# A change to a kernel

A Trainium2 kernel in raw Bass. Each change is traced through the code before it is run; then its result is given, and at the end why.

## The inputs

From the reference program:

~~~python
kernel_name = 'mk_gnn_resnorm_d2_gnn_r8_408538'
_drawn_inputs = setup_inputs
def setup_inputs(seed: int=0):
    np.random.seed(seed)
    _w = jnp.asarray
    def _rec_inputs():
        import jax
        import jax.numpy as jnp
        _gk = jax.random.key(seed)
        x = -0.000202 + 1 * jax.random.normal(jax.random.fold_in(_gk, 1), (12500, 128), jnp.float32)
        src = jax.random.randint(jax.random.fold_in(_gk, 2), (200000,), 0, 12500, jnp.int32)
        dst = jnp.minimum((12500 * jax.random.uniform(jax.random.fold_in(_gk, 3), (200000,)) ** 2.0).astype(jnp.int32), 99999)
        _o = jnp.argsort(dst, stable=True)
        src = src[_o]
        dst = dst[_o]
        return (x, src, dst)
    x, src, dst = _rec_inputs()
    def _L0_gnn_setup():
        import jax, jax.numpy as jnp
        import numpy as np
        N_NODES = 6250
        N_EDGES = 100000
        D = 128
        L = 3
        key = jax.random.key(seed)
        ks = jax.random.split(key, 8)
        h = jax.random.normal(ks[0], (N_NODES, D), dtype=jnp.float32)
        src = jax.random.randint(ks[1], (N_EDGES,), 0, N_NODES, dtype=jnp.int32)
        dst = jax.random.randint(ks[2], (N_EDGES,), 0, N_NODES, dtype=jnp.int32)
        w_scale = 0.05
        W1 = jax.random.normal(ks[3], (L, D, D), dtype=jnp.float32) * w_scale
        b1 = jnp.zeros((L, D), dtype=jnp.float32)
        W2 = jax.random.normal(ks[4], (L, D, D), dtype=jnp.float32) * w_scale
        b2 = jnp.zeros((L, D), dtype=jnp.float32)
        eps = jnp.zeros((L,), dtype=jnp.float32)
        return {'h': h, 'src': src, 'dst': dst, 'W1': W1, 'b1': b1, 'W2': W2, 'b2': b2, 'eps': eps}
    _L0_gnn_all = _L0_gnn_setup()
    _L0_gnn_in = {k: v for k, v in _L0_gnn_all.items() if k in ('W1', 'b1', 'W2', 'b2', 'eps')}
    del _L0_gnn_all
    def _L1_gnn_setup():
        import jax, jax.numpy as jnp
        import numpy as np
        N_NODES = 2500
        N_EDGES = 80000
        CHANNEL = 128
        LEAKY_ALPHA = 0.2
        key = jax.random.key(seed)
        k_h, k_w, k_a, k_s, k_d = jax.random.split(key, 5)
        C = CHANNEL
        h = jax.random.normal(k_h, (N_NODES, C), dtype=jnp.float32)
        w = jax.random.normal(k_w, (2 * C, C), dtype=jnp.float32) * np.sqrt(2.0 / (3 * C))
        a = jax.random.normal(k_a, (C, 1), dtype=jnp.float32) * np.sqrt(2.0 / (C + 1))
        src = jax.random.randint(k_s, (N_EDGES,), 0, N_NODES, dtype=jnp.int32)
        dst = jax.random.randint(k_d, (N_EDGES,), 0, N_NODES, dtype=jnp.int32)
        return {'h': h, 'w': w, 'a': a, 'src': src, 'dst': dst}
    _L1_gnn_all = _L1_gnn_setup()
    _L1_gnn_in = {k: v for k, v in _L1_gnn_all.items() if k in ('w', 'a')}
    del _L1_gnn_all
    return {'x': x, 'src': src, 'dst': dst, 'L0_gnn_W1': _L0_gnn_in['W1'], 'L0_gnn_b1': _L0_gnn_in['b1'], 'L0_gnn_W2': _L0_gnn_in['W2'], 'L0_gnn_b2': _L0_gnn_in['b2'], 'L0_gnn_eps': _L0_gnn_in['eps'], 'L1_gnn_w': _L1_gnn_in['w'], 'L1_gnn_a': _L1_gnn_in['a']}
def setup_inputs(seed=0):
    import zlib
    import numpy as np
    out = dict(_drawn_inputs(seed))
    spreads = {'L0_gnn_b1': (0.0, 0.1), 'L0_gnn_b2': (0.0, 0.1), 'L0_gnn_eps': (0.0, 2.0)}
    factors = {'L1_gnn_w': 4.339, 'L1_gnn_a': 4.181}
    for name, (base, spread) in spreads.items():
        noise = np.random.default_rng([zlib.crc32(name.encode()), seed]).standard_normal(out[name].shape)
        drawn = base * np.exp(spread * noise) if base else spread * noise
        out[name] = jnp.asarray(drawn.astype(out[name].dtype))
    for name, factor in factors.items():
        out[name] = (out[name] * factor).astype(out[name].dtype)
    return out
~~~

## The kernel

This version passes the check below. Parts that the changes do not touch are left out, as marked.

~~~python
from contextlib import ExitStack
import numpy as np
import concourse.bass as bass
from concourse import mybir
from concourse.alu_op_type import AluOpType as ALU
f32 = mybir.dt.float32
bf16 = mybir.dt.bfloat16
i32 = mybir.dt.int32
i16 = mybir.dt.int16
ACT = mybir.ActivationFunctionType
AX = mybir.AxisListType.X
PE_E, DVE_E, SP_E = mybir.EngineType.PE, mybir.EngineType.DVE, mybir.EngineType.SP
P = 128
D = 128
N = 12500
E = 200000
LAYERS = 3
C = 4
W = C * P
CHUNKS = -(-N // P)
NPAD = CHUNKS * P
BLOCKS = -(-CHUNKS // C)
LAST = BLOCKS - 1
C_LAST = CHUNKS - LAST * C
N_LAST = N - (CHUNKS - 1) * P
WINS = CHUNKS
ROWS = -(-E // P)
TPI = 16
HALF = TPI // 2
T = -(-(ROWS + WINS - 1) // TPI) * TPI
TURNS = T // TPI
GROUPS = T // HALF
RG = -(-T // P)
QROWS = RG * P
QPAD = QROWS * P
QUAD = 4
QUADS = TPI // QUAD
PAIRS = TPI // 2
BANKS = 4
PW = D + 1
ROW = PW + D
NEG_SLOPE = 0.2
LN_EPS = 1e-5
EP = 125
EC = E // EP
PP, PC = 112, 116
HI = CHUNKS
LAYER_A, LAYER_B = LAYERS, LAYERS + 1
LOOKED = (0, 1, 2, 3, 4, 5)
FETCHED = (6, 7)
HOT_POOL = (1, 4, 7)
HOT_ACT = (0, 2, 3, 5, 6)
LOOKS = len(LOOKED)
FETCHES = len(FETCHED)
assert LOOKED + FETCHED == tuple(range(HALF))
AHEAD = 8
LAP = AHEAD * HALF
RING = 2 * TPI
LAPS = T // LAP
# ... lines 60 to 62 left out
    def __init__(self, eng, sem):
        self.eng, self.sem, self.base, self.k, self.outer = eng, sem, 0, 0, []
    def add(self, ins):
        ins.then_inc(self.sem, 1)
        self.k += 1
    def wait(self):
        self.eng.wait_ge(self.sem, self.base + self.k)
    def enter(self, turn, per_turn):
        self.outer.append((self.base, self.k, per_turn))
        self.base, self.k = self.base + self.k + turn * per_turn, 0
    def leave(self, turns):
        base, k, per_turn = self.outer.pop()
        assert self.k == per_turn, f"a turn adds {self.k}, not {per_turn}"
        self.base, self.k = base, k + turns * per_turn
def gnn(nc, x, src, dst, w1, b1, w2, b2, eps, w, a, out):
    ctx = ExitStack()
    with ctx:
        def sb(name, shape, dt):
            return ctx.enter_context(nc.sbuf_tensor(name, shape, dt))
        def sem(name):
            return ctx.enter_context(nc.semaphore(name))
        def sems(name, n):
            return [sem(f"{name}{i}") for i in range(n)]
        ds = bass.ds
        edge_src = nc.dram_tensor("edge_src", (QROWS, P), i32).ap()
        edge_dst = nc.dram_tensor("edge_dst", (QROWS, P), i32).ap()
        rel_rows = nc.dram_tensor("rel_rows", (QROWS, P), i16).ap()
        lo_rows = nc.dram_tensor("lo_rows", (QROWS, P), i16).ap()
        tile_info = nc.dram_tensor("tile_info", (RG, P), i32).ap()
        table_g = nc.dram_tensor("table_g", (NPAD, D), f32).ap()
        table_p = nc.dram_tensor("table_p", (NPAD, ROW), f32).ap()
        table_r = nc.dram_tensor("table_r", (NPAD, 1), f32).ap()
        x1_of = nc.dram_tensor("x1_of", (QROWS, P, D), f32).ap()
        agg = sb("agg", [P, CHUNKS * D], f32)
        big = sb("big", [P, CHUNKS * PW], f32)
        q_rows = big[:, :]
        def per_tile(at, dt=f32):
            return big[:, at:at + QROWS].bitcast(dt).rearrange("p (r e) -> p r e", r=RG)
        def per_tile16(at):
            return big[:, at:at + QROWS // 2].bitcast(i16).rearrange("p (r e) -> p r e", r=RG)
        g_dst = per_tile(0, i32)
# ... lines 104 to 141 left out
        rel_t = exp_rel[:, 2, TPI:TPI + T]
        rel_neg_t = exp_rel[:, 3, TPI:TPI + T]
        exp_rel_4 = exp_rel[:, :, :].rearrange("p (k b) t -> p k b t", k=2)
        rows = sb("rows", [P, TPI * ROW], f32)
        slots = rows[:, :].rearrange("p (t f) -> p t f", t=TPI)
        ring = rows[:, 0:RING * D].rearrange("p (t f) -> p t f", t=RING)
        hot = sb("hot", [P, HALF, P], f32)
        idx_now = sb("idx_now", [P, LAP], i32)
        tile_win = sb("tile_win", [1, QROWS], i32)
        work = sb("work", [P, 13 * W + 3 * C * ROW], f32)
        z_t = work[:, 0:2 * W].rearrange("p (s w) -> p s w", s=2)
        g_rows = work[:, 2 * W:4 * W].rearrange("p (s c d) -> p s c d", s=2, c=C)
        hid = work[:, 4 * W:6 * W].rearrange("p (s w) -> p s w", s=2)
        y = work[:, 6 * W:8 * W].rearrange("p (s c d) -> p s c d", s=2, c=C)
        x_in = work[:, 8 * W:11 * W].rearrange("p (s c d) -> p s c d", s=3, c=C)
        x1_t = work[:, 11 * W:13 * W].rearrange("p (s w) -> p s w", s=2)
        p_rows = work[:, 13 * W:13 * W + 3 * C * ROW].rearrange("p (s c f) -> p s c f", s=3, c=C)
        norm = work[:, 13 * W:16 * W].rearrange("p (s c d) -> p s c d", s=3, c=C)
        hot_t = work[:, 0:QUADS * W].rearrange("p (q e) -> p q e", q=QUADS)
        rel_row = work[:, 4 * W:4 * W + HALF * P].bitcast(i16).rearrange("p (h e) -> p h e", h=2)
        pos = work[:, 13 * W:13 * W + BANKS * 2 * PW].rearrange("p (s k d) -> p s k d", s=BANKS, k=2)
        den_hot = work[:, 8 * W:8 * W + 8 * 2 * P].rearrange("p (s h n) -> p s h n", s=8, h=2)
        stats = sb("stats", [P, 2, C, 6], f32)
        mean_var = sb("mean_var", [P, 3, C, 2], f32)
        std = sb("std", [P, 3, C], f32)
        ln_eps = sb("ln_eps", [P, 1], f32)
        rstd = sb("rstd", [P, 3, C], f32)
        shift = sb("shift", [P, 3, C], f32)
        ident = sb("ident", [P, P], f32)
# ... lines 171 to 180 left out
        def piece(n):
            taken[0] += n
            assert taken[0] <= 13 * W + 3 * C * ROW
            return work[:, taken[0] - n:taken[0]]
        ones = piece(P)
        before = piece(P)
# ... lines 187 to 230 left out
        psum = ctx.enter_context(nc.psum_tensor("psum", [P, 8, W], f32))
# ... lines 232 to 277 left out
        free = sem("free")
        row_in = sems("row_in", TPI)
        hot_ready = sem("hot_ready")
        rows_used = sem("rows_used")
# ... lines 282 to 289 left out
        agg_set = sem("agg_set")
# ... lines 291 to 294 left out
        x1_done = sem("x1_done")
        x1_kept = sem("x1_kept")
        x1_flipped = sem("x1_flipped")
        x1_taken = sem("x1_taken")
        pq_done = sem("pq_done")
        p_taken = sem("p_taken")
        q_taken = sem("q_taken")
        p_stored = sems("p_stored", 3)
        kept = sems("kept", 2)
        rel_in = sems("rel_in", 2)
        hot_t_ready = sem("hot_t_ready")
        pos_ready = sem("pos_ready")
        score_ready = sem("score_ready")
        masked = sem("masked")
        exp_made = sem("exp_made")
# ... lines 310 to 336 left out
        CONSTS = 10
        WEIGHTS = 10
        DEN_AFTER_PAIR = {3: 0, 4: 1, 5: 2, 6: 3}
        DEN_AFTER_QUAD = {0: (0, 1), 1: (2, 3)}
        USED = RING
        def stand_alone(eng):
            eng.sem_inc(passed, 1)
        def load_windows(first, engine, n=HALF):
            _, values = nc.values_load_multi_w_load_instructions(
                tile_win[0:1, ds(first, n)], engines=(engine,), min_val=0, max_val=WINS - 1,
                skip_runtime_bounds_check_because="a tile's window, by its making")
            return list(values)
        def n_chunks(b):
            return C_LAST if b == LAST else C
        def agg_chunk(c):
            return agg[:, c * D:(c + 1) * D]
        def agg_block(b):
            return agg[:, b * W:b * W + n_chunks(b) * D]
        def by_chunk(ap, n):
            return ap.rearrange("p (c d) -> p c d", c=n)
        def x_rows(ap, b):
            if b != LAST:
                return [(slice(0, P), slice(0, C), ap[b * W:(b + 1) * W, :].rearrange("(c p) d -> p c d", p=P))]
            n0 = LAST * W
            n1 = n0 + (C_LAST - 1) * P
            return [(slice(0, P), slice(0, C_LAST - 1), ap[n0:n1, :].rearrange("(c p) d -> p c d", p=P)),
                    (slice(0, N_LAST), slice(C_LAST - 1, C_LAST), ap[n1:N, :].rearrange("(c p) d -> p c d", c=1))]
        def table_block(table, b):
            n = n_chunks(b)
            return table[b * W:b * W + n * P, :].rearrange("(c p) f -> p c f", p=P)
        def uses(b, k):
            return b // k
        def x_parts(b):
            return 2 if b == LAST else 1
        def gathers(no, turn):
            return 16 * (no * TURNS + turn + 1)
        def pairs(no, lap):
            return 32 * (no * (T // RING) + lap + 1)
        def laps(no, lap):
            return 16 * (no * LAPS + lap + 1)
        def flip(eng, bank, rows_in, n):
            for c in range(n):
                ins = eng.transpose(bank[:, c * P:(c + 1) * P], rows_in(c), ident[:, :])
            return ins
        block = ctx.enter_context(nc.Block())
        @block.sync
        def _(sp):
# ... lines 384 to 390 left out
            sp.dma_start(given_dst[0:EP - 1, EC:EC + 1], dst[EC:E].rearrange("(p e) -> p e", e=EC)[:, 0:1],
                         allow_slow_non_contiguous=True).then_inc(given_in, 16)
            for ours, pad in ((edge_src, pad_src), (edge_dst, pad_dst)):
                sp.dma_start(ours.rearrange(flat)[E:QPAD].rearrange("(p e) -> p e", p=PP),
# ... lines 395 to 399 left out
            sp.dma_start(last_i[:, :], edge_dst[:, P - 1:P].rearrange("(r p) o -> p (r o)", p=P),
                         allow_slow_non_contiguous=True).then_inc(last_in, 16)
            sp.wait_ge(info_taken, 1)
            sp.dma_start(tile_info, info_t[0:RG, :]).then_inc(info_out, 16)
            sp.wait_ge(info_out, 16)
            sp.dma_start(tile_win[:, :], tile_info.rearrange("r p -> (r p)").rearrange("(o t) -> o t", o=1)).then_inc(info_in, 16)
            def stage(lane, group):
                sp.dma_start(idx_now[:, lane * HALF:(lane + 1) * HALF], src_t[:, ds(group * HALF, HALF)]).then_inc(staged[lane], 16)
            def stage_first():
                for lane in range(AHEAD):
                    stage(lane, lane)
            def stage_ahead(no):
                with sp.Fori(0, LAPS - 1) as i:
                    for lane in range(AHEAD):
                        sp.wait_ge(rows_used, USED + no * T + i * LAP + (lane + 1) * HALF)
                        stage(lane, (i + 1) * AHEAD + lane)
                for lane in range(AHEAD):
                    sp.wait_ge(rows_used, USED + no * T + (LAPS - 1) * LAP + (lane + 1) * HALF)
                    stage(lane, lane)
            def keep_half(turn, h):
                for q in range(2 * h, 2 * h + 2):
                    for j in range(q * QUAD, (q + 1) * QUAD):
                        sp.wait_ge(row_in[j], gathers(LAYER_A, turn))
                    sp.dma_start(x1_of[ds(turn * TPI + q * QUAD, QUAD), :, :].rearrange("r e d -> e r d"),
                                 slots[:, q * QUAD:(q + 1) * QUAD, PW:ROW]).then_inc(kept[h], 16)
            def release(group_turn, h):
                sp.wait_ge(kept[h], 32 * (group_turn + 1))
                stand_alone(sp)
                sp.wait_ge(rows_used, USED + LAYER_A * T + group_turn * TPI + (h + 1) * HALF)
                sp.sem_inc(free, 1)
            def stage_and_keep():
                sp.sem_inc(free, 2)
                with sp.Fori(0, LAPS - 1) as i:
                    for lane in range(AHEAD):
                        turn, h = i * (AHEAD // 2) + lane // 2, lane % 2
                        keep_half(turn, h)
                        stage(lane, (i + 1) * AHEAD + lane)
                        release(turn, h)
                for lane in range(AHEAD):
                    turn, h = (LAPS - 1) * (AHEAD // 2) + lane // 2, lane % 2
                    keep_half(turn, h)
                    if lane < AHEAD - 2:
                        release(turn, h)
            def store_g(stage_no, b):
                s = b % 2
                sp.wait_ge(g_rows_done, stage_no * BLOCKS + b + 1)
                sp.dma_start(table_block(table_g, b), g_rows[:, s, 0:n_chunks(b), :]).then_inc(table_out[s], 16)
            def load_x(b):
                for p, c, rows_of_x in x_rows(x, b):
                    sp.dma_start(x_in[p, b % 3, c, :], rows_of_x).then_inc(x_loaded[b % 3], 16)
            sp.wait_ge(g_taken, QUADS)
            stage_first()
            sp.wait_ge(g_ready, 2)
# ... lines 453 to 467 left out
                    load_x(k + 3)
                if k >= 2:
                    b = k - 2
                    sp.wait_ge(p_taken, b + 1)
                    sp.dma_start(table_block(table_p, b), p_rows[:, b % 3, 0:n_chunks(b), :]).then_inc(p_stored[b % 3], 16)
            stage_and_keep()
            for h in range(2):
                sp.wait_ge(kept[h], 32 * TURNS)
            sp.wait_ge(rows_used, USED + LAYER_B * T)
            def load_quad(q, turn):
                sp.dma_start(slots[:, q * QUAD:(q + 1) * QUAD, 0:D],
                             x1_of[ds(turn * TPI + q * QUAD, QUAD), :, :].rearrange("r e d -> e r d")).then_inc(x1_in[q], 16)
            for q in range(QUADS):
                load_quad(q, 0)
            sp.wait_ge(rden_taken, 1)
            sp.dma_start(table_r.rearrange("(h p) o -> h (p o)", p=P), rden_rows).then_inc(rden_out, 16)
            with sp.Fori(0, TURNS - 1) as i:
                for q in range(QUADS):
                    sp.wait_ge(rows_used, USED + LAYER_B * T + i * TPI + (q + 1) * QUAD)
                    stand_alone(sp)
                    load_quad(q, i + 1)
# ... lines 489 to 495 left out
        def _(pool):
# ... lines 497 to 514 left out
            with pool.If(pool.value_load(unordered[0:1, 0:1], min_val=0, max_val=E) > 0):
# ... lines 516 to 523 left out
                pool.sem_inc(regrouped, 1)
            def gather_edges(table, to, landed):
                for r in range(RG):
                    pool.indirect_dma_start(out=to[:, r, :], out_offset=None, in_=table,
                                            in_offset=bass.IndirectOffsetOnAxis(ap=row_i[:, r:r + 1], axis=0)) \
                        .then_inc(landed, 16)
            pool.wait_ge(pairs_ready, 1)
            gather_edges(edge_src, g_src, src_in)
            gather_edges(edge_dst, g_dst, dst_in)
            def gather(lane, j, table, wide):
                at = lane * HALF + j
                if wide == D:
                    to, landed = ring[:, at % RING, :], row_in[at % RING // 2]
                else:
                    to, landed = slots[:, at % TPI, 0:wide], row_in[at % TPI]
                pool.indirect_dma_start(out=to, out_offset=None, in_=table,
                                        in_offset=bass.IndirectOffsetOnAxis(ap=idx_now[:, at:at + 1], axis=0)) \
                    .then_inc(landed, 16)
            def gather_rows(no, table, wide):
                with pool.Fori(0, LAPS) as i:
                    for lane in range(AHEAD):
                        pool.wait_ge(staged[lane], laps(no, i))
                        if no == LAYER_A:
                            pool.wait_ge(free, i * AHEAD + lane + 1)
                            stand_alone(pool)
                        for j in range(HALF):
                            if no != LAYER_A and j % QUAD == 0:
                                pool.wait_ge(rows_used, USED - RING + no * T + i * LAP + lane * HALF + j + QUAD)
                                stand_alone(pool)
                            gather(lane, j, table, wide)
            gather_rows(0, x, D)
            for l in range(1, LAYERS):
                for s in range(2):
                    pool.wait_ge(table_out[s], 16 * l * len(range(s, BLOCKS, 2)))
                gather_rows(l, table_g, D)
            for k in range(BLOCKS + 1):
# ... lines 560 to 566 left out
                if k >= 1:
                    b = k - 1
                    n = n_chunks(b)
                    pool.wait_ge(x1_done, b + 1)
                    pool.tensor_copy(by_chunk(agg_block(b), n), p_rows[:, b % 3, 0:n, PW:ROW]).then_inc(x1_kept, 1)
            for s in range(3):
                pool.wait_ge(p_stored[s], 16 * len(range(s, BLOCKS, 3)))
            gather_rows(LAYER_A, table_p, ROW)
            def weigh_half(turn, h):
                pool.wait_ge(weight_ready, 2 * turn + h + 1)
                for j in HOT_POOL:
                    t = h * HALF + j
                    pool.wait_ge(rows_used, USED - HALF + LAYER_B * T + turn * TPI + t + 1)
                    stand_alone(pool)
                    pool.tensor_scalar(hot[:, j, :], iota_f[:, :], scalars[:, h, 1, 0, j:j + 1], scalars[:, h, 0, 0, j:j + 1],
                                       ALU.is_equal, ALU.mult).then_inc(hot_pool, 1)
            def fetch_half(group, h):
                pool.wait_ge(idx_ready, group + 1)
                stand_alone(pool)
                for k, j in enumerate(FETCHED):
                    pool.indirect_dma_start(out=rden_ones[:, h, 0, j:j + 1], out_offset=None, in_=table_r,
                                            in_offset=bass.IndirectOffsetOnAxis(ap=idx_now[:, h * FETCHES + k:h * FETCHES + k + 1], axis=0)) \
                        .then_inc(rden_in[h * FETCHES + k], 16)
# ... lines 590 to 599 left out
        def _(act):
# ... lines 601 to 603 left out
            act.dma_start(w_pq[:, :].rearrange("p (h c) -> p h c", h=2)[:, :, 0:D],
                          w.rearrange("(h f) c -> f h c", h=2)).then_inc(const_in, 16)
            def row_of(of, l):
                return of[l, :].rearrange("(o d) -> o d", o=1).to_broadcast([P, D])
            act.dma_start(w1_s[:, :], w1[0, :, :]).then_inc(weights_in, 16)
            act.dma_start(w2_s[:, :], w2[LAYERS - 1, :, :]).then_inc(weights_in, 16)
            act.dma_start(b1_s[:, :], b1[0, :].rearrange("(p o) -> p o", o=1)).then_inc(weights_in, 16)
            act.dma_start(b2_last[:, :], row_of(b2, LAYERS - 1)).then_inc(weights_in, 16)
            act.dma_start(w1_next, w1[1:LAYERS, :, :].rearrange("l f d -> f l d")).then_inc(weights_in, 16)
            act.dma_start(w2_first, w2[0:LAYERS - 1, :, :].rearrange("l f d -> f l d")).then_inc(weights_in, 16)
            for l in range(LAYERS - 1):
                act.dma_start(b1_wide[:, l, :], row_of(b1, l + 1)).then_inc(weights_in, 16)
                act.dma_start(b2_col[:, l:l + 1], b2[l, :].rearrange("(p o) -> p o", o=1)).then_inc(weights_in, 16)
            X_PARTS, PART = 4, -(-(CHUNKS - 1) // 4)
# ... lines 618 to 634 left out
            def take_z(k):
                act.wait_ge(z_flipped, k + 1)
                if k >= 2:
                    act.wait_ge(up_done, k - 1)
                n = n_chunks(k)
                act.activation(z_t[:, k % 2, 0:n * P], ps[k % 2][:, 0:n * P], ACT.Copy).then_inc(z_taken, 1)
            def relu(stage_no, k, bank, ready, bias):
                act.wait_ge(ready, stage_no * BLOCKS + k + 1)
                if k >= 2:
                    act.wait_ge(down_done, stage_no * BLOCKS + k - 1)
                n = n_chunks(k)
                if bias:
                    ins = act.activation(hid[:, k % 2, 0:n * P], bank[:, 0:n * P], ACT.Relu, bias=b1_s[:, :])
                else:
                    ins = act.activation(hid[:, k % 2, 0:n * P], bank[:, 0:n * P], ACT.Relu)
                ins.then_inc(hid_done, 1)
            def deviation(m, s, n):
                act.wait_ge(var_ready, m + 1)
                act.activation(std[:, s, 0:n], mean_var[:, s, 0:n, 1], ACT.Sqrt, bias=ln_eps[:, :]).then_inc(std_ready, 1)
# ... lines 654 to 660 left out
            for k in range(BLOCKS + 2):
# ... lines 662 to 672 left out
                if k >= 2:
                    act.wait_ge(pq_done, b + 1)
                    act.activation(p_rows[:, b % 3, 0:n, 0:PW], psum[:, 4:4 + n, 0:PW], ACT.Copy).then_inc(p_taken, 1)
            act.sem_inc(pos_ready, BANKS)
            def load_rel(h, turn):
                act.dma_start(rel_row[:, h, :], rel_rows[ds(turn * TPI + h * HALF, HALF), :]
                              .rearrange("(o g) e -> o (g e)", o=1).to_broadcast([P, HALF * P])).then_inc(rel_in[h], 16)
            def exponentials(i):
                act.wait_ge(masked, i + 1)
                act.activation(exp_now[:, :], masked_s[:, :], ACT.Exp).then_inc(exp_made, 1)
                act.wait_ge(exp_made, i + 1)
                act.activation(exp_ps, exp_now[:, :], ACT.Copy).then_inc(exp_ready, 1)
                act.activation(exp_neg[:, ds(i * TPI, TPI)], exp_now[:, :], ACT.Copy, scale=-1.0)
                act.activation(exp_t[:, ds(i * TPI, TPI)], exp_now[:, :], ACT.Copy).then_inc(exp_kept, 1)
            def score_turn(i, last):
                exponentials(i)
                for j in range(PAIRS):
                    if not last and j % (PAIRS // 2) == 1:
                        h = j // (PAIRS // 2)
                        act.wait_ge(hot_t_ready, i * QUADS + 2 * h + 2)
                        load_rel(h, i + 1)
                    if j % 2 == 0:
                        act.wait_ge(score_ready, i * QUADS + j // 2 + 1)
                    act.wait_ge(rows_used, USED + LAYER_A * T + i * TPI + 2 * j + 2)
                    of = by_chunk(ps[j % BANKS][:, 0:2 * PW], 2)
                    act.activation(pos[:, j % BANKS, :, 0:D], of[:, :, 0:D], ACT.Relu)
                    act.activation(pos[:, j % BANKS, :, D:PW], of[:, :, D:PW], ACT.Copy).then_inc(pos_ready, 1)
# ... lines 700 to 708 left out
            def load_lo(s, group):
                act.dma_start(lo_row[:, s, 0:LOOKS * P], lo_rows[ds(group * HALF, LOOKS), :]
                              .rearrange("(o g) e -> o (g e)", o=1).to_broadcast([P, LOOKS * P])).then_inc(lo_in[s], 16)
# ... lines 712 to 717 left out
                def distance(n):
                    j = HOT_ACT[n]
                    act.wait_ge(hot_act, len(HOT_ACT) * (group + 2) + max(n - 1, 0))
                    act.activation(away[:, n % 2, :], iota_f[:, :], ACT.Abs, bias=scalars[:, h, 1, 1, j:j + 1]).then_inc(away_ready, 1)
                def weigh(n):
                    j = HOT_ACT[n]
                    t = h * HALF + j
                    act.wait_ge(away_ready, len(HOT_ACT) * group + n + 1)
                    act.wait_ge(rows_used, USED - HALF + LAYER_B * T + turn * TPI + t + 1)
                    act.activation(hot[:, j, :], away[:, n % 2, :], ACT.Relu, bias=scalars[:, h, 0, 0, j:j + 1],
                                   scale=scalars[:, h, 0, 1, j:j + 1]).then_inc(hot_act, 1)
# ... lines 729 to 764 left out
        def _(pe):
# ... lines 766 to 781 left out
            for l in range(LAYERS - 1):
                pe.transpose(ps[5][:, l * P:(l + 1) * P], w2_first[:, l, :], ident[:, :]).then_inc(w2_flipped, 1)
            pe.wait_ge(counted, 1)
            for r in range(RG):
                ins = pe.matmul(ps[0][:, 0:WINS], ones[:, :], below[:, r, :], start=(r == 0), stop=(r == RG - 1))
            ins.then_inc(summed_b, 1)
            pe.wait_ge(info_ready, 1)
            pe.transpose(ps[4][:, 0:P], info, ident[:, :]).then_inc(info_flipped, 1)
            pe.wait_ge(b2_ready, 1)
            for l in range(LAYERS - 1):
                pe.wait_ge(w2_taken, l + 1)
                pe.matmul(ps[6][:, l * D:(l + 1) * D], w2_flat[:, l, :], w1_next[:, l, :], start=True, stop=True)
                pe.matmul(ps[7][:, l * D:(l + 1) * D], b2_wide[:, l, :], w1_next[:, l, :], start=True,
                          stop=True).then_inc(w21_done, 1)
            def flip_edges(no, of):
                for q in range(QUADS):
                    m = no * QUADS + q
                    if m >= BANKS:
                        pe.wait_ge(g_taken, m - BANKS + 1)
                    for r in range(4 * q, min(4 * q + 4, RG)):
                        ins = pe.transpose(ps[m % BANKS][:, (r - 4 * q) * P:(r - 4 * q + 1) * P], of[:, r, :], ident[:, :])
                    ins.then_inc(g_flipped, 1)
# ... lines 804 to 806 left out
            flip_edges(1, g_rel)
            pe.wait_ge(g_taken, 2 * QUADS)
            def row_of(t, wide):
                return slots[:, t, 0:wide]
            def sum_tiles(no):
                with pe.Fori(0, T // RING) as i:
                    for t in range(RING):
                        q = (t % HALF) // QUAD
                        if t % QUAD == 0:
                            pe.wait_ge(added[q * QUAD + QUAD - 1], no * GROUPS + i * (RING // HALF) + t // HALF + 1)
                            pe.wait_ge(hot_ready, no * 2 * GROUPS + i * (RING // QUAD) + t // QUAD + 1)
                        if t % 2 == 0:
                            pe.wait_ge(row_in[t // 2], pairs(no, i))
                        ins = pe.matmul(ps[q][:, (t % QUAD) * D:(t % QUAD + 1) * D], hot[:, t % HALF, :], ring[:, t, :], start=True, stop=True)
                        if t % QUAD == QUAD - 1:
                            ins.then_inc(rows_used, QUAD)
                pe.wait_ge(added[HALF - 1], (no + 1) * GROUPS + 1)
            def flip_z(stage_no, k, bank):
                n = n_chunks(k)
                flip(pe, bank, lambda c: agg_chunk(k * C + c), n).then_inc(z_flipped, 1)
            def down(stage_no, k, bank, weight):
                n = n_chunks(k)
                pe.wait_ge(hid_done, stage_no * BLOCKS + k + 1)
                for c in range(n):
                    ins = pe.matmul(bank[:, c * D:(c + 1) * D], hid[:, k % 2, c * P:(c + 1) * P], weight, start=True, stop=True)
                ins.then_inc(down_done, 1)
            sum_tiles(0)
            pe.wait_ge(w21_taken, LAYERS - 1)
            for k in range(BLOCKS + 2):
# ... lines 836 to 839 left out
                if 1 <= k <= BLOCKS:
# ... lines 841 to 844 left out
                    n = n_chunks(b)
                    pe.matmul(ps[2 + b % 2][:, 0:n * P], w1_s[:, :], z_t[:, b % 2, 0:n * P], start=True, stop=True).then_inc(up_done, 1)
                if k >= 2:
                    b = k - 2
# ... lines 849 to 865 left out
            for k in range(BLOCKS + 2):
# ... lines 867 to 870 left out
                if k >= 2:
# ... lines 872 to 874 left out
                    if b >= 1:
                        pe.wait_ge(x1_taken, b)
                    flip(pe, ps[2], lambda c: p_rows[:, b % 3, c, PW:ROW], n).then_inc(x1_flipped, 1)
                if k < BLOCKS:
                    if k >= 2:
# ... lines 880 to 892 left out
            pe.wait_ge(q_taken, BLOCKS)
            def add_den(i, q):
                pe.wait_ge(den_hot_ready, i * QUADS + q + 1)
                for t in range(q * QUAD, (q + 1) * QUAD):
                    ins = pe.matmul(den_ps, den_hot[:, t % 8, 1, :], den_hot[:, t % 8, 0, 0:HI], start=False, stop=False)
                ins.then_inc(den_added, QUAD)
            pe.wait_ge(info_in, 16)
            pe.matmul(den_ps, zeros[:, :], zeros[:, 0:HI], start=True, stop=False)
            with pe.Fori(0, TURNS) as i:
                for h in range(2):
                    windows = load_windows(i * TPI + h * HALF, PE_E)
                    for j in range(h * PAIRS // 2, (h + 1) * PAIRS // 2):
                        pe.wait_ge(pos_ready, i * PAIRS + j + 1)
                        if j % 2 == 0:
                            pe.wait_ge(hot_t_ready, i * QUADS + j // 2 + 1)
                        for k in range(2):
                            t = 2 * j + k
                            sums = ps[j % BANKS][:, k * PW:(k + 1) * PW]
                            pe.matmul(sums, hot_t[:, t // QUAD, (t % QUAD) * P:(t % QUAD + 1) * P],
                                      q_rows[:, ds(windows[t - h * HALF] * PW, PW)], start=True, stop=False)
                            pe.wait_ge(row_in[t], gathers(LAYER_A, i))
                            ins = pe.matmul(sums, ident[:, :], row_of(t, PW), start=False, stop=True)
                        ins.then_inc(rows_used, 2)
                        if j in DEN_AFTER_PAIR:
                            add_den(i, DEN_AFTER_PAIR[j])
            for q in range(QUADS):
                add_den(TURNS, q)
            pe.matmul(den_ps, zeros[:, :], zeros[:, 0:HI], start=False, stop=True).then_inc(den_added, 1)
            def look_up(s, group):
                pe.wait_ge(lo_hot_ready, group + 1)
                for j in LOOKED:
                    to = ps[4 + 2 * s + j // QUAD][:, (j % QUAD) * HI:(j % QUAD + 1) * HI]
                    for k in range(3):
                        ins = pe.matmul(to, lo_hot[:, s, j * P:(j + 1) * P], rden_3[:, k, :], start=(k == 0), stop=(k == 2))
                ins.then_inc(looked_up, 1)
            def sum_half(turn, h):
                group = 2 * turn + h
                for j in range(HALF):
# ... lines 931 to 933 left out
                    if j in HOT_ACT:
                        pe.wait_ge(hot_act, len(HOT_ACT) * (group + 2) + HOT_ACT.index(j) + 1)
                    else:
                        pe.wait_ge(hot_pool, len(HOT_POOL) * (group + 2) + HOT_POOL.index(j) + 1)
                    if j % QUAD == 0:
                        pe.wait_ge(x1_in[2 * h + j // QUAD], 16 * (turn + 1))
                    pe.matmul(ps[j // 2][:, (j % 2) * D:(j % 2 + 1) * D], hot[:, j, :], row_of(h * HALF + j, D),
                              start=True, stop=True).then_inc(rows_used, 1)
            pe.wait_ge(rden_whole, 1)
            pe.transpose(ps[3][0:HI, 0:P], rden, ident[:, :]).then_inc(rden_flipped, 1)
            pe.wait_ge(rden_ready, 1)
            pe.wait_ge(rden_taken, 1)
# ... lines 946 to 1054 left out
            def take_edges(no, to):
                for q in range(QUADS):
                    m = no * QUADS + q
                    wide = min(4 * P, QROWS - 4 * P * q)
                    dve.wait_ge(g_flipped, m + 1)
                    dve.tensor_copy(to[:, 4 * P * q:4 * P * q + wide], ps[m % BANKS][:, 0:wide]).then_inc(g_taken, 1)
# ... lines 1061 to 1074 left out
            def hot_quad(group, q):
                first = group * HALF + q * QUAD
                dve.tensor_tensor(hot[:, q * QUAD:(q + 1) * QUAD, :],
                                  iota_ps.rearrange("p (o n) -> p o n", o=1).to_broadcast([P, QUAD, P]),
                                  rel_t[:, ds(first, QUAD)].rearrange("p (t o) -> p t o", o=1).to_broadcast([P, QUAD, P]),
                                  ALU.is_equal).then_inc(hot_ready, 1)
            def sums_of(window):
                to = agg[:, ds(window * D, D)]
                dve.lower_ap(to)
                return to
            def add_tile(t, window, sums, summed):
                to = sums_of(window)
                if summed:
                    dve.wait_ge(rows_used, USED + LAYER_B * T + t + summed)
                dve.wait_ge(bank_free, HALF + t)
                dve.tensor_tensor(to, to, sums, ALU.add).then_inc(bank_free, 1)
            def add_quad(l, group, q, windows):
                for j in range(q * QUAD, (q + 1) * QUAD):
                    to = sums_of(windows[j])
                    if j % QUAD == 0:
                        dve.wait_ge(rows_used, USED + l * T + group * HALF + (q + 1) * QUAD)
                    if j:
                        dve.wait_ge(added[j - 1], l * GROUPS + group + 2)
                    else:
                        dve.wait_ge(added[HALF - 1], l * GROUPS + group + 1)
                    dve.tensor_tensor(to, to, ps[q][:, (j % QUAD) * D:(j % QUAD + 1) * D], ALU.add).then_inc(added[j], 1)
# ... lines 1101 to 1104 left out
                def sum_turn(turn, last):
                    windows = load_windows(turn * TPI, DVE_E, TPI)
                    for h in range(2):
                        for q in range(2):
                            add_quad(l, 2 * turn + h, q, windows[h * HALF:(h + 1) * HALF])
                            if not (last and h):
                                hot_quad(2 * turn + h + 1, q)
# ... lines 1112 to 1137 left out
            def moments(ready, value, of, k, n):
                dve.wait_ge(ready, value)
                for c in range(n):
                    ins = dve.bn_stats(stats[:, k % 2, c, :], of(c))
                own.add(ins)
                own.wait()
                for c in range(n):
                    ins = dve.bn_aggr(mean_var[:, k % 3, c, :], stats[:, k % 2, c, :])
                ins.then_inc(var_ready, 1)
            def inverse(m, s, n):
                dve.wait_ge(var_ready, m + 1)
                dve.wait_ge(std_ready, m + 1)
                own.add(dve.reciprocal(rstd[:, s, 0:n], std[:, s, 0:n]))
                own.wait()
# ... lines 1152 to 1176 left out
            def wide(col, n):
                return col.rearrange("p (t o) -> p t o", o=1).to_broadcast([P, QUAD, n])
            def iotas(n):
                return iota_ps[:, 0:n].rearrange("p (o n) -> p o n", o=1).to_broadcast([P, QUAD, n])
            def den_quad(i, q):
                here = slice(q * QUAD, (q + 1) * QUAD)
                at = slice((q % 2) * QUAD, (q % 2 + 1) * QUAD)
                dve.wait_ge(den_added, i * TPI + (q + 1) * QUAD)
                own.add(dve.tensor_tensor(den_hot[:, at, 0, 0:HI], iotas(HI), wide(hilo[:, 0, here], HI), ALU.is_equal))
                dve.tensor_tensor(den_hot[:, at, 1, :], iotas(P), wide(hilo[:, 1, here], P), ALU.is_equal)
                own.wait()
                dve.tensor_tensor(den_hot[:, at, 0, 0:HI], den_hot[:, at, 0, 0:HI], wide(exp_ps[:, here], HI),
                                  ALU.mult).then_inc(den_hot_ready, 1)
            def scores(i, k):
                dve.wait_ge(pos_ready, BANKS + i * PAIRS + 2 * k + 2)
                at = slice((k % 2) * 2, (k % 2) * 2 + 2)
                of = pos[:, at, :, :].rearrange("p s k d -> p (s k) d")
                own.add(dve.tensor_tensor(of, of, a_ps.rearrange("p (o d) -> p o d", o=1).to_broadcast([P, QUAD, PW]), ALU.mult))
                own.wait()
                dve.tensor_reduce(score[:, k * QUAD:(k + 1) * QUAD], of, axis=AX, op=ALU.add).then_inc(score_ready, 1)
            def mask_scores(i):
                dve.wait_ge(score_ready, 2 + i * QUADS)
                own.add(dve.tensor_tensor(score[:, :], score[:, :], inside[:, :], ALU.mult))
                own.wait()
                dve.tensor_tensor(masked_s[:, :], score[:, :], outside[:, :], ALU.add).then_inc(masked, 1)
            def hot_pairs(i, d):
                if d % 2 == 0:
                    dve.wait_ge(rel_in[d // 2], 16 * (i + 1))
                dve.wait_ge(rows_used, USED + LAYER_A * T + (i - 1) * TPI + QUAD * (d + 1))
                dve.tensor_scalar(hot_t[:, d, :], rel_row[:, d // 2, (d % 2) * QUAD * P:(d % 2 + 1) * QUAD * P],
                                  node_c[:, 0:1], None, ALU.is_equal).then_inc(hot_t_ready, 1)
            def score_turn(i, last):
                mask_scores(i)
                hot_pairs(i, 2)
                hot_pairs(i, 3)
                for k in range(QUADS):
                    scores(i, k)
                    if k == 0:
                        dve.wait_ge(exp_ready, i + 1)
                    for q in DEN_AFTER_QUAD.get(k, ()):
                        den_quad(i, q)
                    if k == QUADS // 2:
                        dve.tensor_single_scalar(hilo_i[:, 0, :], src_t[:, ds(i * TPI, TPI)], 7, ALU.logical_shift_right)
                        own.add(dve.tensor_single_scalar(hilo_i[:, 1, :], src_t[:, ds(i * TPI, TPI)], P - 1, ALU.bitwise_and))
                        own.add(dve.tensor_copy(rel_turn[:, :], rel_t[:, ds(i * TPI, TPI)]))
                        own.wait()
                        dve.tensor_copy(hilo[:, :, :], hilo_i[:, :, :])
                        own.add(dve.tensor_scalar(inside[:, :], rel_turn[:, :], 0.0, None, ALU.is_ge))
                        own.wait()
                        own.add(dve.scalar_tensor_tensor(inside[:, :], rel_turn[:, :], float(P), inside[:, :], ALU.is_lt, ALU.mult))
                        own.wait()
                        own.add(dve.tensor_scalar(outside[:, :], inside[:, :], 1e30, -1e30, ALU.mult, ALU.add))
                    if k >= QUADS // 2 and not last:
                        hot_pairs(i + 1, k - QUADS // 2)
# ... lines 1231 to 1274 left out
            def hot_lo(s, lap):
                dve.wait_ge(lo_in[s], 16 * (lap + 1))
                dve.tensor_scalar(lo_hot[:, s, 0:LOOKS * P], lo_row[:, s, 0:LOOKS * P], node_c[:, 0:1], None,
                                  ALU.is_equal).then_inc(lo_hot_ready, 1)
# ... lines 1279 to 1297 left out
            def add_half(turn, h, windows):
                group = 2 * turn + h
                for j in range(HALF):
                    add_tile(group * HALF + j, windows[j], ps[j // 2][:, (j % 2) * D:(j % 2 + 1) * D],
                             0 if j % QUAD else QUAD)
# ... lines 1303 to 1333 left out
_INS = ["x", "src", "dst", "L0_gnn_W1", "L0_gnn_b1", "L0_gnn_W2", "L0_gnn_b2", "L0_gnn_eps", "L1_gnn_w", "L1_gnn_a"]
def kernel(**inputs):
    import concourse.bacc as bacc
    from concourse.bass_utils import run_bass_kernel_spmd
    nc = bacc.Bacc("TRN2", target_bir_lowering=False, num_devices=1)
    arrays, args = {}, []
    for name in _INS:
        given = np.ascontiguousarray(inputs[name])
        arrays[f"in_{name}"] = given
        args.append(nc.dram_tensor(f"in_{name}", given.shape, mybir.dt.from_np(given.dtype), kind="ExternalInput").ap())
    out = nc.dram_tensor("out", (N, D), f32, kind="ExternalOutput").ap()
    gnn(nc, *args, out)
    return run_bass_kernel_spmd(nc, [arrays], core_ids=[0]).results[0]["out"]
~~~

## The check

Each version is built for the chip and then run in the instruction-level simulator with its race detector on. The run must end, and the outputs must be finite and agree with the reference within bounds. A version can fail by a data race, a semaphore race, a deadlock, NaN or inf, wrong values, a read of memory that it has not written, or a refusal by the build. The simulator fills memory that was never written with NaN and refuses most reads of bytes that still belong to an earlier tile. The race detector takes semaphore waits and drains, with what follows from them, as order. Queue order serves between TensorE's matmuls and transposes, except in the row-tile case below; on another engine it does not order a compute instruction's write after an earlier compute instruction's read, whatever the distance. It also counts as data races, when nothing orders them, two engines on one PSUM bank and 32-partition quadrant, reads included; two matmuls from different row tiles of one tiling mode into one bank and quadrant; and two Pool instructions in which different Q7 cores both read or both write the same 16 partitions, the cores being counted from each operand's start partition. A wait on an engine's compute instruction covers its earlier compute instructions. Most reads of SBUF or PSUM bytes last written under another tensor's name are refused, padding included.

## Change 1, to the kernel above

~~~diff
--- before.py
+++ after.py
@@ -145,7 +145,8 @@
         rows = sb("rows", [P, TPI * ROW], f32)
         slots = rows[:, :].rearrange("p (t f) -> p t f", t=TPI)
         ring = rows[:, 0:RING * D].rearrange("p (t f) -> p t f", t=RING)
-        hot = sb("hot", [P, HALF, P], f32)
+        hot_mem = sb("hot", [P, QUAD * ROW], f32)
+        hot = hot_mem[:, 0:HALF * P].rearrange("p (t n) -> p t n", t=HALF)
         idx_now = sb("idx_now", [P, LAP], i32)
         tile_win = sb("tile_win", [1, QROWS], i32)
         work = sb("work", [P, 13 * W + 3 * C * ROW], f32)
@@ -159,8 +160,15 @@
         norm = work[:, 13 * W:16 * W].rearrange("p (s c d) -> p s c d", s=3, c=C)
         hot_t = work[:, 0:QUADS * W].rearrange("p (q e) -> p q e", q=QUADS)
         rel_row = work[:, 4 * W:4 * W + HALF * P].bitcast(i16).rearrange("p (h e) -> p h e", h=2)
-        pos = work[:, 13 * W:13 * W + BANKS * 2 * PW].rearrange("p (s k d) -> p s k d", s=BANKS, k=2)
-        den_hot = work[:, 8 * W:8 * W + 8 * 2 * P].rearrange("p (s h n) -> p s h n", s=8, h=2)
+        pos_at = 10 * W
+        wide_at = pos_at + BANKS * 2 * PW
+        pos = work[:, pos_at:wide_at].rearrange("p (s k d) -> p s k d", s=BANKS, k=2)
+        den_hot = work[:, 6 * W:6 * W + 8 * 2 * P].rearrange("p (s h n) -> p s h n", s=8, h=2)
+        assert wide_at + 3 * QUAD * ROW <= 13 * W + 3 * C * ROW
+        wide_mem = [rows[:, k * QUAD * ROW:(k + 1) * QUAD * ROW] for k in range(4)] + [hot_mem[:, :]] + \
+                   [work[:, wide_at + k * QUAD * ROW:wide_at + (k + 1) * QUAD * ROW] for k in range(3)]
+        wide_quads = [mem.rearrange("p (t f) -> p t f", t=QUAD) for mem in wide_mem]
+        assert len(wide_quads) * QUAD == RING
         stats = sb("stats", [P, 2, C, 6], f32)
         mean_var = sb("mean_var", [P, 3, C, 2], f32)
         std = sb("std", [P, 3, C], f32)
@@ -300,7 +308,7 @@
         p_taken = sem("p_taken")
         q_taken = sem("q_taken")
         p_stored = sems("p_stored", 3)
-        kept = sems("kept", 2)
+        kept = sems("kept", QUADS)
         rel_in = sems("rel_in", 2)
         hot_t_ready = sem("hot_t_ready")
         pos_ready = sem("pos_ready")
@@ -368,8 +376,6 @@
             return b // k
         def x_parts(b):
             return 2 if b == LAST else 1
-        def gathers(no, turn):
-            return 16 * (no * TURNS + turn + 1)
         def pairs(no, lap):
             return 32 * (no * (T // RING) + lap + 1)
         def laps(no, lap):
@@ -416,30 +422,31 @@
                 for lane in range(AHEAD):
                     sp.wait_ge(rows_used, USED + no * T + (LAPS - 1) * LAP + (lane + 1) * HALF)
                     stage(lane, lane)
-            def keep_half(turn, h):
-                for q in range(2 * h, 2 * h + 2):
-                    for j in range(q * QUAD, (q + 1) * QUAD):
-                        sp.wait_ge(row_in[j], gathers(LAYER_A, turn))
-                    sp.dma_start(x1_of[ds(turn * TPI + q * QUAD, QUAD), :, :].rearrange("r e d -> e r d"),
-                                 slots[:, q * QUAD:(q + 1) * QUAD, PW:ROW]).then_inc(kept[h], 16)
-            def release(group_turn, h):
-                sp.wait_ge(kept[h], 32 * (group_turn + 1))
+            def keep_quad(lap, q):
+                at = q % len(wide_quads)
+                for k in range(QUAD // 2):
+                    sp.wait_ge(row_in[(at * QUAD) // 2 + k], pairs(LAYER_A, lap * (LAP // RING) + q // len(wide_quads)))
+                sp.dma_start(x1_of[ds(lap * LAP + q * QUAD, QUAD), :, :].rearrange("r e d -> e r d"),
+                             wide_quads[at][:, :, PW:ROW]).then_inc(kept[q % QUADS], 16)
+            def release(lap, q):
+                sp.wait_ge(kept[q % QUADS], 16 * (lap * (LAP // TPI) + q // QUADS + 2))
                 stand_alone(sp)
-                sp.wait_ge(rows_used, USED + LAYER_A * T + group_turn * TPI + (h + 1) * HALF)
+                sp.wait_ge(rows_used, USED + LAYER_A * T + lap * LAP + (q + 1) * QUAD)
                 sp.sem_inc(free, 1)
+            def keep_lap(lap, more):
+                for lane in range(AHEAD):
+                    for q in range(2 * lane, 2 * lane + 2):
+                        keep_quad(lap, q)
+                        if q % 2 == 1 and more:
+                            stage(lane, (lap + 1) * AHEAD + lane)
+                        release(lap, q - 2)
             def stage_and_keep():
-                sp.sem_inc(free, 2)
+                for k in range(QUADS):
+                    sp.sem_inc(kept[k], 16)
+                sp.sem_inc(free, len(wide_quads) - 2)
                 with sp.Fori(0, LAPS - 1) as i:
-                    for lane in range(AHEAD):
-                        turn, h = i * (AHEAD // 2) + lane // 2, lane % 2
-                        keep_half(turn, h)
-                        stage(lane, (i + 1) * AHEAD + lane)
-                        release(turn, h)
-                for lane in range(AHEAD):
-                    turn, h = (LAPS - 1) * (AHEAD // 2) + lane // 2, lane % 2
-                    keep_half(turn, h)
-                    if lane < AHEAD - 2:
-                        release(turn, h)
+                    keep_lap(i, True)
+                keep_lap(LAPS - 1, False)
             def store_g(stage_no, b):
                 s = b % 2
                 sp.wait_ge(g_rows_done, stage_no * BLOCKS + b + 1)
@@ -471,8 +478,8 @@
                     sp.wait_ge(p_taken, b + 1)
                     sp.dma_start(table_block(table_p, b), p_rows[:, b % 3, 0:n_chunks(b), :]).then_inc(p_stored[b % 3], 16)
             stage_and_keep()
-            for h in range(2):
-                sp.wait_ge(kept[h], 32 * TURNS)
+            for k in range(QUADS):
+                sp.wait_ge(kept[k], 16 * (TURNS + 1))
             sp.wait_ge(rows_used, USED + LAYER_B * T)
             def load_quad(q, turn):
                 sp.dma_start(slots[:, q * QUAD:(q + 1) * QUAD, 0:D],
@@ -532,10 +539,8 @@
             gather_edges(edge_dst, g_dst, dst_in)
             def gather(lane, j, table, wide):
                 at = lane * HALF + j
-                if wide == D:
-                    to, landed = ring[:, at % RING, :], row_in[at % RING // 2]
-                else:
-                    to, landed = slots[:, at % TPI, 0:wide], row_in[at % TPI]
+                slot, landed = at % RING, row_in[at % RING // 2]
+                to = ring[:, slot, :] if wide == D else wide_quads[slot // QUAD][:, slot % QUAD, :]
                 pool.indirect_dma_start(out=to, out_offset=None, in_=table,
                                         in_offset=bass.IndirectOffsetOnAxis(ap=idx_now[:, at:at + 1], axis=0)) \
                     .then_inc(landed, 16)
@@ -543,12 +548,12 @@
                 with pool.Fori(0, LAPS) as i:
                     for lane in range(AHEAD):
                         pool.wait_ge(staged[lane], laps(no, i))
-                        if no == LAYER_A:
-                            pool.wait_ge(free, i * AHEAD + lane + 1)
-                            stand_alone(pool)
                         for j in range(HALF):
-                            if no != LAYER_A and j % QUAD == 0:
-                                pool.wait_ge(rows_used, USED - RING + no * T + i * LAP + lane * HALF + j + QUAD)
+                            if j % QUAD == 0:
+                                if no == LAYER_A:
+                                    pool.wait_ge(free, i * (LAP // QUAD) + (lane * HALF + j) // QUAD + 1)
+                                else:
+                                    pool.wait_ge(rows_used, USED - RING + no * T + i * LAP + lane * HALF + j + QUAD)
                                 stand_alone(pool)
                             gather(lane, j, table, wide)
             gather_rows(0, x, D)
@@ -898,23 +903,29 @@
                 ins.then_inc(den_added, QUAD)
             pe.wait_ge(info_in, 16)
             pe.matmul(den_ps, zeros[:, :], zeros[:, 0:HI], start=True, stop=False)
-            with pe.Fori(0, TURNS) as i:
+            def score_turn(lap, u):
+                turn = lap * (RING // TPI) + u
                 for h in range(2):
-                    windows = load_windows(i * TPI + h * HALF, PE_E)
+                    windows = load_windows(turn * TPI + h * HALF, PE_E)
                     for j in range(h * PAIRS // 2, (h + 1) * PAIRS // 2):
-                        pe.wait_ge(pos_ready, i * PAIRS + j + 1)
+                        pe.wait_ge(pos_ready, turn * PAIRS + j + 1)
                         if j % 2 == 0:
-                            pe.wait_ge(hot_t_ready, i * QUADS + j // 2 + 1)
+                            pe.wait_ge(hot_t_ready, turn * QUADS + j // 2 + 1)
                         for k in range(2):
                             t = 2 * j + k
                             sums = ps[j % BANKS][:, k * PW:(k + 1) * PW]
                             pe.matmul(sums, hot_t[:, t // QUAD, (t % QUAD) * P:(t % QUAD + 1) * P],
                                       q_rows[:, ds(windows[t - h * HALF] * PW, PW)], start=True, stop=False)
-                            pe.wait_ge(row_in[t], gathers(LAYER_A, i))
-                            ins = pe.matmul(sums, ident[:, :], row_of(t, PW), start=False, stop=True)
+                            if k == 0:
+                                pe.wait_ge(row_in[u * PAIRS + j], pairs(LAYER_A, lap))
+                            ins = pe.matmul(sums, ident[:, :], wide_quads[(u * TPI + t) // QUAD][:, t % QUAD, 0:PW],
+                                            start=False, stop=True)
                         ins.then_inc(rows_used, 2)
                         if j in DEN_AFTER_PAIR:
-                            add_den(i, DEN_AFTER_PAIR[j])
+                            add_den(turn, DEN_AFTER_PAIR[j])
+            with pe.Fori(0, T // RING) as i:
+                for u in range(RING // TPI):
+                    score_turn(i, u)
             for q in range(QUADS):
                 add_den(TURNS, q)
             pe.matmul(den_ps, zeros[:, :], zeros[:, 0:HI], start=False, stop=True).then_inc(den_added, 1)
~~~

### Trace

1. Hunks in order.
 - `hot` becomes a view of `hot_mem`, [P, 1028] words under the name "hot".
 - `pos` moves to 10W, `den_hot` to 6W. `wide_quads` is eight buffers of 4 x 257 words: four in `rows`, one in `hot_mem`, three in `work`.
 - `kept` grows from 2 to 4; `gathers` is removed.
 - SP: `keep_quad`, `release` and `keep_lap` replace the half-turn forms. `kept` is primed by 16 and `free` by 6; the final `kept` waits change.
 - Pool: layer A gathers use 32 slots, `row_in[at % RING // 2]` and one `free` wait per quad.
 - PE: the score loop runs T // RING trips with two turns each.

2. Sizes. CHUNKS = 98, BLOCKS = 25, C_LAST = 2, T = 1664, TURNS = 104, LAP = 64, LAPS = 26, RING = 32, W = 512. `work` has 6656 + 3084 = 9740 words. New map: `hot_t` 0..2048, `rel_row` 2048..3072, `den_hot` 3072..5120, `pos` 5120..6152, then wide quads 5, 6, 7 at 6152..7180, 7180..8208, 8208..9236. Nothing here overlaps within the score phase, and 9236 is below 9740. SBUF grows by 16 bytes per partition, too little to matter.

3. Do the `row_in` counts agree? Earlier layers leave each semaphore at 3 * 52 * 32 = 4992. In layer A, lap 0 of the ring adds two DMAs of 16, and `pairs(3, 0)` = 32 * 157 = 5024, which needs both. PE uses `row_in[u * PAIRS + j]`: turn 1, pair 7 gives 15, slots 30 and 31. SP uses `(at * QUAD) // 2 + k`: at = 7 gives 14 and 15. The last value is 32 * 208 = 6656 on both sides. The next lap's two DMAs sit behind the same quad's release, which follows SP's wait and PE's use, so no later increment can fill an earlier count.

4. Can `free` starve or overrun? It starts at 6, and Pool's quad n waits for n + 1. SP step 0 releases q = -2: `kept[2]` >= 16 * (0 - 1 + 2) = 16, met by the priming, and the `rows_used` target is USED + 3T - 4, already reached. Step 1 is alike, so `free` is 8 and the first eight quads have buffers. Releasing quad r brings `free` to r + 9, admitting quad r + 8, exactly the reuse of its slot. SP step q needs gather q, which needs q + 1 against 6 + q available. Release of q - 2 needs SP's copy of that quad and PE work, both on tiles already gathered. No cycle appears.

5. Do the `kept` values match? Quad 0 waits `kept[0]` >= 32: priming plus its DMA. Quad 4's DMA on the same semaphore is issued after that wait. Lap 1, q = 0: the release of q = -2 asks `kept[2]` >= 16 * 5, priming plus quads 2, 6, 10, 14. At the end each has 104 DMAs plus priming, 16 * 105, as the final wait asks. The Trainium skill's DMA page advises a dedicated semaphore that is 0 at first DMA use. Here SP adds 16 first, but each wait needs the whole sum and only one DMA per semaphore is in flight, so no wait is met by a different mixture.

6. Is `idx_now` restaged too soon? `stage(lane, ...)` follows `keep_quad` of quads 2*lane and 2*lane + 1, which wait for all eight gathers of that lane. That closes it.

7. PE operands: `wide_quads[(u * TPI + t) // QUAD][:, t % QUAD, 0:PW]` is a contiguous 129-column moving operand in SBUF, one row per partition; the output is unchanged. The windows start at turn * 16 + h * 8, as before. `rows_used` still gains 2 per pair.

8. Quad 4 lives in `hot_mem`. Earlier PE reads of `hot` end before the P/Q matmuls, which `p_stored` covers through ACT and SP. Afterwards layer B writes `hot` after `rows_used` >= USED + 4T - 8 + t + 1, past tiles T-16..T-13, the last ones in quad 4. SP's copy out of that quad must be finished too: SP waits for all `kept` before it stores `rden_rows`, and the fetched weights come from `table_r`. The body of `weights_of` is left out, so that last link is not certain, but the dependence points the right way. `lo_row`, `lo_hot` and `away` have unseen places and are not judged.

9. The new `pos` and `den_hot` places: `x1_t` is read by PE before `pq_done`, which ACT waits for at b = 24 before its first `pos` write. `y` and `x_in` feed x1, which precedes the same `pq_done`. DVE's readers of `y` and `x_in` are left out, but their results lead into that chain.

10. Quads 5 to 7 are new DMA destinations over `p_rows` (slot 0 at 6656, slot 1 at 7684, slot 2 at 8712). Who still reads `p_rows`? SP's stores do, and Pool waits for all `p_stored`. PE's `flip` reads precede `pq_done`, hence `p_stored`. ACT's writes precede the store. The fourth reader is Pool itself: `pool.tensor_copy(by_chunk(agg_block(b), n), p_rows[:, b % 3, 0:n, PW:ROW]).then_inc(x1_kept, 1)`.

11. Last trip by hand: b = 24, slot 0, n = 2. It reads columns 129..256 of two rows, words 6785..6912 and 7042..7169. Quad 5 covers 6152..7180: its gather of slot 22 writes 6666..6922 and of slot 23 writes 6923..7179. Both reads are overwritten.

12. What separates that read from the gather? After the copy Pool executes `p_stored` waits, `staged[lane]` and `free`. `p_stored` for block 24 follows `p_taken`, `pq_done` and `x1_done`, all of which can happen before the copy ends. `staged` for lap 0 was raised at the end of layer 2's staging. Quad 5 asks for `free` >= 6, which the unconditional `sp.sem_inc(free, len(wide_quads) - 2)` supplies. None follows `x1_kept` = 25, and no printed Pool line between them waits for it.

13. Does Pool's queue order close it? Under the check's rule, queue order off TensorE does not order a compute instruction's write after an earlier compute instruction's read, at any distance, and likely not this gather's write after the copy's read. The Trainium skill's GPSIMD page says that completion gates what waits on the semaphore and does not hold back the next Pool instruction. `stand_alone(pool)` only increments `passed`, which is not a completion of the copy. Before the change the gathers landed only in `rows`, which this copy never reads, so the pair is new.

14. Quads 6 and 7 meet the copies of blocks 22 and 23 in slots 1 and 2. Their extra `free` counts come through SP's `row_in` waits on Pool-issued DMAs, which likewise do not wait for the copies.

15. Forecast: the counts, ring slots and releases hold. The first fault expected is the gather into quad 5 against Pool's own last copy out of `p_rows`, an unordered write after a read: a data race. The doubt is whether the detector treats a DMA issued by Pool as following Pool's earlier compute. Priming `kept` and the unseen layer B buffers rank below.

Verdict before the run: it fails with a data race (chance of passing: 36 in 100).

### Result

The version failed with a data race.

~~~text
RaceCondition: Single-core race (core 0)
WRITE(work) without proper synchronization with prior op READ(work) which is Pool instruction #5083, but this WRITE is only synchronized with Pool instructions through #5081. The current op is SDMA packets on SWDGE queue 0 (qPoolDynamic) engines 0,1,2,3,4,5,6,7,8,9,10,11,12,13,14,15 (#5040 on engine 0).
Prior Instruction I-2316 :  PL TensorCopy wait:S[x1_done]>=25 out=[dt.float32@agg_set+12288:[[12544, 128], [1, 256]]] in=[dt.float32@work_set+6785:[[9740, 128], [257, 2], [1, 128]]]  update:S[x1_kept]++1
Current Instruction I-2426 :  PL DMACopy out=[dt.float32@work_set+6666:[[9740, 128], [1, 257]]] in=[dt.float32@table_p_set:[[257, 12544], [1, 257]], dt.int32@idx_now_set+22:[[64, 128], [1, 1]], R[Pool_last_index_2424]] queue=qPoolDynamic mode=Copy oob_is_err=True cce_op=AluOpType.bypass single_packet=False ant_dge_precooked=False  update:S[row_in11]+=16
~~~

## Trying a fix

Steps 11 and 12 found it: Pool #5083, `I-2316`, reads `work_set+6785`, two rows of 128; `I-2426` writes 257 words from 6666, ordered only after #5081. Pool needs `x1_kept` at BLOCKS before layer A's gathers; that one wait also covers quads 6 and 7.

~~~diff
--- before.py
+++ after.py
@@ -577,4 +577,5 @@
             for s in range(3):
                 pool.wait_ge(p_stored[s], 16 * len(range(s, BLOCKS, 3)))
+            pool.wait_ge(x1_kept, BLOCKS)
             gather_rows(LAYER_A, table_p, ROW)
             def weigh_half(turn, h):
~~~

Each of the 25 printed copies adds 1 to `x1_kept`, so the wait for BLOCKS is reachable from Pool's earlier work alone and orders every later gather after all the copies. No space or new count is needed. The remaining risk is a fault hidden behind this one: layer B's buffers in left-out lines may meet quads 5 to 7, or its writes of `hot` may meet SP's last read of quad 4. Chance of passing: 77 in 100.

The patched version passed the check.

The run confirms that the wait on `x1_kept` cures this fault and that layer B's unseen buffers raise no second one in the check; the patched version was not run on a chip. It also makes the gathers into quads 0 to 4, which touch no word of `p_rows`, wait for Pool's last copies. A wait inside `gather_rows` before quad 5 would also serve. Eight wide quads and 32 slots remain.

## Why change 1 failed

The deciding rule is the check's, that it takes waits and drains, with what follows from them, as order: GpSimd's queue order does not order the write of a DMA that it issues after its earlier compute instruction's read. The GPSIMD page of the Trainium skill agrees that completion does not hold back the next Pool instruction. Before the change layer A's gathers landed in `rows`, which Pool's copy does not read, so no wait was needed. On a chip no printed wait guarantees the order either. Pool issues 22 gathers between the copy and the one that the message names, so whether the bytes would be lost is not shown, and it was not run.

The trace in hindsight. The forecast was right, by the real cause. Steps 11 to 13 decided it, on the copy that step 10 quotes.

Step 10 is false in "The fourth reader": it lists two readers (SP's stores, PE's `flip`) and ACT's writes, so Pool's copy is the third reader.

Step 15's doubt is settled: the detector does not take a Pool-issued DMA as following Pool's earlier compute. Step 14 is true of the counts it names, but a race with block 22's copy does not follow from them: Pool issues the copies of blocks 22, 23 and 24 in that order, so with block 24's copy at #5083 block 22's is at #5081 or earlier, and the message gives order through #5081. Whether block 23's copy was unordered is not shown. The patched version's wait covers them too.

Steps 8 and 9 rested partly on left-out lines.

To carry over. When a DMA destination is moved onto memory that the issuing engine's own compute instruction read earlier, look for a wait or drain that orders the write after that read: a wait on the instruction's completion semaphore, or on anything that follows its completion. GpSimd's queue order does not supply that order. Check whether primed credits let the first writes pass without it.
